# Graph layer that gathers, mixes and sums neighbour features per node

A Trainium2 kernel in raw Bass, and a series of changes to it. Each change is traced through the code, then its result is given.

A prologue over 13 chunks of up to four 128-row tiles normalises `x`, runs the first matmuls, and leaves a gather table of 140-word node rows and a bf16 copy of the products in `parts`. The main part walks `SLOTS` on the scalar, vector and tensor engines in the same order, through stages 0 to 5. Destinations below `D0` are summed with count matrices, 49 units in each of stages 1 to 5, in banks 3 to 6; the others go through 398 gather groups, which Pool fetches into `ring`, the vector engine turns into `eq` and `mask`, the tensor engine sums in banks 0 and 7, and `add_group` accumulates in `acc`. If `flag` is set, a general path runs as well before the output matmuls. Hand-written semaphores such as `group_summed`, `masks_ready`, `added` and `unit_done` give all cross-engine order.

## The inputs

The reference program's inputs, by name, type and shape:

~~~text
x: float32 [6250, 128]
src: int32 [200000]
dst: int32 [200000]
L0_gnn_W1: float32 [128, 128]
L0_gnn_b1: float32 [128]
L0_gnn_WA: float32 [128, 128]
L0_gnn_WB: float32 [4, 128]
L0_gnn_W2: float32 [128, 256]
L0_gnn_b2: float32 [128]
~~~

## The kernel

This version passes the check below. Parts that the changes do not touch are left out, as marked.

~~~python
import concourse.bass as bass
from concourse import mybir
from contextlib import ExitStack
P = 128
N = 6250
E = 200000
D = 128
MIX = 4
PL = MIX + 1
SPL = 3
NT = -(-N // P)
NCH = -(-NT // 4)
EARLY = 10
AHEAD = 6
CBUFS = 3
NN = NT * P
ET = 1568
GP = 112
GC = ET // GP
PAD_DST = 1 << 20
EPS = 1e-5
RSQRT_BITS = 0x5F3759DF
EDGE = [0, 100, 400, 698, 996, 1294, 1536]
K = len(EDGE) - 1
WIDE = [EDGE[k + 1] - EDGE[k] for k in range(K)]
FROM = [0, 191, 388, 516, 617, 705]
TO = [204, 404, 528, 630, 717, 781]
GSZ = [6, 3, 2, 2, 2, 1]
CWS = [10, 10, 10, 10, 10, 8]
CW = max(CWS)
S = K - 1
LOWEST = EDGE[2]
PITCH = [max(WIDE[2::2]), LOWEST]
SW = max(WIDE[2:])
GROUPS = [(TO[k] - FROM[k]) // GSZ[k] for k in range(K)]
ORDER = list(range(K - 1, -1, -1))
TILE0 = {k: sum(TO[j] - FROM[j] for j in ORDER[:ORDER.index(k)]) for k in ORDER}
GROUP0 = {k: sum(GROUPS[j] for j in ORDER[:ORDER.index(k)]) for k in ORDER}
CTT = sum(TO[k] - FROM[k] for k in range(K))
CGG = sum(GROUPS)
EXACT = 256
GUARD = 8192.0
D0 = EDGE[K]
DT = D0 // P
G0 = 768
G1 = 1564
G = 2
W = 24
TG = G1 - G0
NG = TG // G
NA = N - D0 + W
R = 10
ROW = 140
TP = 2 * (D + MIX)
NP = 1 + SPL * MIX
SLOT = PL * W
EV = MIX + 2
EV_LAST = 2 * MIX
EV_BANK = [2, 4, 5, 6]
MB = 4
EB = 6
HA = 6
HB = 4
LEAD = 16
CROW = LEAD + SPL * MIX * D
CB = 4
AB = 7
NAB = NT // AB
WROWS = MIX * SPL
PRE = 30
GATHERS = [36, 68, 76, 76, 76, 66]
LOW_GROUPS = [0, 14, 13, 7, 0, 0]
assert sum(GATHERS) == NG and len(GATHERS) == S + 1 and DT * P == D0
assert sum(LOW_GROUPS) == GROUPS[0] and len(LOW_GROUPS) == S + 1
GPS = 4
U = GPS * G
STEPS = ET // U
NGG = ET // G
PASSES = -(-N // W)
NACC = N + W
MS = 3
class Count:
    def __init__(self, chunk, index, number, first):
        self.chunk = chunk
        self.index = index
        self.number = number
        self.first = first
        self.size = GSZ[chunk]
        self.key = TILE0[chunk] + GSZ[chunk] * index
class Slot:
    def __init__(self, stage, at, unit, gathers, counts):
        self.stage = stage
        self.at = at
        self.unit = unit
        self.gathers = gathers
        self.counts = counts
def share(n, q, slots):
    return range(n * q // slots, n * (q + 1) // slots) if 0 <= q < slots else range(0)
def weave(a, b):
    at = [((i + 0.5) / len(part), n, x) for n, part in enumerate((a, b)) for i, x in enumerate(part)]
    return [x for _, _, x in sorted(at)]
# ... lines 102 to 122 left out
SLOTS = schedule()
KEYS = [c.key + t for slot in SLOTS for c in slot.counts for t in range(c.size)]
BUILT = [sum(len(slot.counts) for slot in SLOTS if slot.stage < s) for s in range(S + 1)]
def half(k):
    return k % 2 if k else 1
def first_column(k):
    return EDGE[1] if k % 2 else 0
def moving(k):
    return (0, LOWEST) if k == 1 else (first_column(k), first_column(k) + WIDE[k])
def sum_columns(k):
    n = moving(k)[1] - moving(k)[0]
    banks = MIX if k == 1 else 2
    return [(m, n // banks * m, n // banks * (m + 1)) for m in range(banks)]
def gnn_kernel(nc, x, src_e, dst_e, dst_g, w1t, b1, wat, wbt, w2t, b2, out):
# ... lines 137 to 141 left out
    ALU = mybir.AluOpType
    ACT = mybir.ActivationFunctionType
    AX = mybir.AxisListType
    ctx = ExitStack()
    with ctx:
        def sb(name, shape, dt=f32):
            return ctx.enter_context(nc.sbuf_tensor(name, shape, dt))
        def sem(name):
            return ctx.enter_context(nc.semaphore(name))
        def dram(name, shape, dt=f32):
            return nc.dram_tensor(name, shape, dt, kind="Internal").ap()
# ... lines 153 to 161 left out
        HALF = NT * PITCH[0] // 2
        ACC0 = HALF + NT * PITCH[1] // 2
        big = sb("big", [P, ACC0 + PL * NA])
        def at(first, size):
            return big[:, first:first + size]
        counts = [at(b * HALF, NT * PITCH[b] // 2).bitcast(bf16).rearrange("p (a n) -> p a n", n=PITCH[b]) for b in (0, 1)]
        acc = at(ACC0, PL * NA).rearrange("p (m n) -> p m n", m=PL)
        dn = at(0, MIX * D0).rearrange("p (m n) -> p m n", m=MIX)
        assert MIX * D0 <= HALF and NT * D <= ACC0 - HALF
        QW = 3104 + R * ROW + CTT + -(-CTT // 2) + HA * NT * CW // 2 + MIX * SW
        q = sb("q", [P, QW])
        cbuf = q[:, 0:CB * CROW // 2].bitcast(bf16).rearrange("p (b x) -> p b x", b=CB)
        RING0 = CB * CROW // 2
        ring = q[:, RING0:RING0 + R * ROW].rearrange("p (s d) -> p s d", d=ROW)
        ring_b = q[:, RING0:RING0 + R * ROW].bitcast(bf16).rearrange("p (s d) -> p s d", d=2 * ROW)
        KEY0 = RING0 + R * ROW
        nkey_b = q[:, KEY0:KEY0 + CTT]
        KA_WORDS = -(-CTT // 2)
        key_a = q[:, KEY0 + CTT:KEY0 + CTT + KA_WORDS].bitcast(f16)
        HOT0 = KEY0 + CTT + KA_WORDS
        hot_a = q[:, HOT0:HOT0 + HA * NT * CW // 2].bitcast(bf16).rearrange("p (s n) -> p s n", s=HA)
        STAGE0 = HOT0 + HA * NT * CW // 2
        stage = q[:, STAGE0:STAGE0 + MIX * SW].rearrange("p (m n) -> p m n", m=MIX)
        sstage = sb("sstage", [NP, LOWEST])
        src_g = sb("src_g", [P, TG], i32)
# ... lines 187 to 208 left out
        def pro(first, size):
            return at(first, size)
# ... lines 211 to 228 left out
        TAIL = [CBUFS * 4 * MIX * D, CBUFS * 4 * CROW // 2, 2 * 4 * ROW, 32, GC * P]
# ... lines 230 to 239 left out
        EARLY_ZERO = [ACC0, TAIL0 - 2 * GC]
        LAST = range(NCH - CBUFS, NCH)
        ZEROED = 3 + 2 * CBUFS
# ... lines 243 to 255 left out
        FR = max(CGG, NG)
# ... lines 257 to 286 left out
        ps = ctx.enter_context(nc.psum_tensor("ps", [P, 8, 512], f32))
        XQ = [0, 4, 16, 32, NT]
        XP = len(XQ) - 1
# ... lines 290 to 329 left out
        part_lo = sem("part_lo")
        parts_stored = [sem(f"parts_stored{i}") for i in range(CBUFS)]
        row_stored = [sem(f"row_stored{i}") for i in range(2)]
        own_ready = sem("own_ready")
        own_added = sem("own_added")
        own_stored = sem("own_stored")
        own_loaded = [sem(f"own_loaded{i}") for i in range(4)]
        gathered = [sem(f"gathered{i}") for i in range(R)]
        eq_ready = sem("eq_ready")
        masks_ready = sem("masks_ready")
        group_summed = sem("group_summed")
        added = sem("added")
        hot_a_ready = sem("hot_a_ready")
        off_ready = sem("off_ready")
        hot_b_ready = sem("hot_b_ready")
        counted = sem("counted")
        counts_added = sem("counts_added")
        cbuf_loaded = [sem(f"cbuf_loaded{i}") for i in range(CB)]
        unit_done = sem("unit_done")
# ... lines 349 to 382 left out
        GBANKS = (0, 7, 1)
        def group_psum(g, c0, c1):
            first = SLOT * (g % 2)
            return ps[:, GBANKS[g // 2 % 2], first + c0:first + c1]
        block = ctx.enter_context(nc.Block())
        def tiles(c):
            return range(4 * c, min(4 * c + 4, NT))
        def cols(c):
            return slice(512 * c, 512 * c + P * len(tiles(c)))
        def x_part(c):
            return next(i for i in range(XP) if 4 * c < XQ[i + 1])
        ETILES = [(a, min(a + 4, DT)) for a in range(0, DT, 4)] + [(a, min(a + 4, NT)) for a in range(DT, NT, 4)]
        NE = len(ETILES)
        NDENSE = -(-DT // 4)
        def agg(c, m0, m1):
            a0, a1 = ETILES[c]
            if c < NDENSE:
                return dn[:, m0:m1, P * a0:P * a1]
            return acc[:, m0:m1, P * a0 - D0:P * a1 - D0]
        def general_path(eng, step):
            eng.wait_ge(general_ready, 1)
            widest = eng.value_load(span[0:1, 0:1], min_val=0, max_val=N)
            with eng.Fori(0, PASSES) as w:
                with eng.If(widest >= w * W):
                    with eng.Fori(0, STEPS) as i:
                        step(i, w * STEPS + i)
        def flagged(eng):
            eng.wait_ge(flag_ready, 1)
            return eng.value_load(flag[0:1, 0:1], min_val=0, max_val=1)
        def count_wait(k):
            if k == 0:
                return 1
            r = (K - 1 - k) // 2
            return (1 if k % 2 == (K - 1) % 2 else NAB) + NAB * r
        @block.sync
        def _(sp):
# ... lines 419 to 436 left out
            for c in range(NCH + 3):
# ... lines 438 to 446 left out
                if c >= 3:
# ... lines 448 to 451 left out
                    sp.dma_start(parts[:, 4 * b:4 * b + k, :], c3[:, b % CBUFS, 0:k, :])\
                        .then_inc(parts_stored[b % CBUFS], 16)
            sp.wait_ge(keys_ready, 1)
            for u in range(S * NT):
                s, a = 1 + u // NT, u % NT
                if s == 1 and a % 4 == 0:
                    c = a // 4
                    sp.wait_ge(parts_stored[c % CBUFS], 16 * (c // CBUFS + 1))
                if u >= CB:
                    sp.wait_ge(unit_done, u - CB + 1)
                sp.dma_start(cbuf[:, u % CB, :], parts[:, a, :]).then_inc(cbuf_loaded[u % CB], 16)
                if s >= 2 and a == 4:
                    k = K + 1 - s
                    sp.wait_ge(evacuated, EV * (s - 1))
                    sp.dma_start(dense_d[:, :, EDGE[k]:EDGE[k + 1]], stage[:, :, 0:WIDE[k]]).then_inc(dense_stored, 16)
                    sp.dma_start(sums_d[:, EDGE[k]:EDGE[k + 1]], sstage[:, 0:WIDE[k]]).then_inc(dense_stored, 16)
                if s == S and a == 18:
                    sp.wait_ge(counted, CTT)
                    sp.wait_ge(hot_b_ready, -(-CTT // HB))
                    sp.dma_start(tmin_r, bounds[0:1, :]).then_inc(rows_loaded, 16)
                    sp.dma_start(tmax_r, bounds[1:2, :]).then_inc(rows_loaded, 16)
# ... lines 473 to 482 left out
            sp.wait_ge(evacuated, EV * (S - 1) + EV_LAST)
            sp.dma_start(sums_d[:, 0:LOWEST], sstage[:, 0:LOWEST]).then_inc(dense_stored, 16)
            with sp.If(flagged(sp) >= 1):
                sp.wait_ge(unit_done, S * NT)
                sp.wait_ge(added, NG)
                sp.wait_ge(dn_loaded, 16 * (S - 1))
                sp.wait_ge(dense_stored, 32 * (S - 1) + 16)
                sp.dma_start(src_a, src_e).then_inc(ld_general, 16)
                sp.dma_start(dloc_a.bitcast(i32), dst_e).then_inc(ld_general, 16)
                sp.dma_start(tmin_a, bounds[0:1, :].to_broadcast([P, ET])).then_inc(ld_general, 16)
                sp.dma_start(tmax_a, bounds[1:2, :]).then_inc(ld_general, 16)
                sp.wait_ge(general_gelu, MIX)
                sp.dma_start(dense_d, acc_g[:, 0:MIX, 0:D0]).then_inc(general_stored, 16)
                sp.dma_start(rest_d, acc_g[:, :, D0:NACC]).then_inc(general_stored, 16)
                sp.dma_start(sums_d[:, 0:D0], acc_g[0:NP, MIX, 0:D0]).then_inc(general_stored, 16)
                sp.wait_ge(general_stored, 48)
                sp.dma_start(dn, dense_d).then_inc(general_loaded, 16)
                sp.dma_start(acc, rest_d).then_inc(general_loaded, 16)
                sp.wait_ge(general_loaded, 32)
            sp.wait_ge(edges_done, 1)
            sp.wait_ge(dn_loaded, 16 * (S - 1))
            sp.wait_ge(dense_stored, 32 * (S - 1) + 16)
            sp.dma_start(sums_d[:, D0:NN], acc[0:NP, MIX, 0:NN - D0]).then_inc(sums_stored, 16)
            sp.sem_inc(edges_done, 1)
            sp.wait_ge(sums_stored, 16)
            sp.dma_start(sums_n, sums_d.rearrange("r (p a) -> p r a", a=NT)).then_inc(sums_loaded, 16)
            sp.wait_ge(unit_done, S * NT)
            sp.wait_ge(own_stored, 16 * NCH)
            for i in range(4):
                a = slice(16 * i, min(16 * i + 16, NT))
                sp.dma_start(x_own[:, a, :], own[:, a, :]).then_inc(own_loaded[i], 16)
            sp.dma_start(w2a_sb, w2t[:, 0, :]).then_inc(ld_w2a, 16)
# ... lines 515 to 526 left out
        def _(pool):
            pool.memset(ident, 0.0).then_inc(consts, 1)
            pool.iota(iota[:, :], [[1, W]], base=0, channel_multiplier=0,
                      allow_small_or_imprecise_dtypes=True).then_inc(consts, 1)
            pool.iota(iota_a[:, :], [[1, NT * CW]], base=0, channel_multiplier=0,
                      allow_small_or_imprecise_dtypes=True).then_inc(consts, 1)
            pool.iota(iota_b[:, :], [[1, P]], base=0, channel_multiplier=0,
                      allow_small_or_imprecise_dtypes=True).then_inc(consts, 1)
            pool.wait_ge(consts, 4)
            pool.affine_select(out=ident, in_=ident, compare_op=ALU.not_equal, fill=1.0,
                               base=0, pattern=[[-1, P]], channel_multiplier=1).then_inc(consts, 1)
            pool.memset(ones[:, :], 1.0).then_inc(consts, 1)
            pool.memset(zero[:, :], 0.0).then_inc(consts, 1)
            for k in range(K + 1):
                pool.memset(edge_t[:, k:k + 1], float(EDGE[k])).then_inc(smalls, 1)
# ... lines 542 to 545 left out
            pool.memset(shifts[:, 1:2], P.bit_length() - 1).then_inc(smalls, 1)
            pool.memset(row_b[:, :, :, TP:2 * ROW], 0.0).then_inc(row_set, 1)
            pool.memset(c3[:, :, :, 0:LEAD], 0.0).then_inc(row_set, 1)
            pool.wait_ge(row_set, 2)
            pool.memset(row_b[:, :, :, TP:TP + 1], 1.0).then_inc(row_set, 1)
            pool.memset(big[:, EARLY_ZERO[0]:EARLY_ZERO[1]], 0.0).then_inc(early_zeroed, 1)
            pool.wait_ge(ld_b2, 16)
            pool.wait_ge(row_set, 3)
            for c in range(NCH + 4):
                if c < NCH:
                    k = len(tiles(c))
                    pool.wait_ge(z_ready, c + 1)
                    pool.tensor_tensor(x_sb[:, 4 * c:4 * c + k, :], x_sb[:, 4 * c:4 * c + k, :],
                                       b2_sb[:, None, :].to_broadcast([P, k, D]), ALU.add).then_inc(b2_added, 1)
                if c >= 4:
                    b = c - 4
# ... lines 562 to 564 left out
                    def part(s):
                        return row_b[:, b % 2, 0:k, TP + 1 + MIX * s:TP + 1 + MIX * (s + 1)]
# ... lines 567 to 578 left out
                    if b >= CBUFS:
                        pool.wait_ge(part_lo, b - CBUFS + 1)
                    pool.tensor_tensor(cf[:, b % CBUFS, 0:k, :, :],
                                       row[:, b % 2, 0:k, None, 0:D].to_broadcast([P, k, MIX, D]),
                                       row[:, b % 2, 0:k, D:D + MIX][:, :, :, None].to_broadcast([P, k, MIX, D]),
                                       ALU.mult).then_inc(products_made, 1)
            pool.wait_ge(row_stored[0], 16 * ((NCH + 1) // 2))
            pool.wait_ge(row_stored[1], 16 * (NCH // 2))
            pool.wait_ge(ld_src_g, 16)
            pool.wait_ge(keys_ready, 1)
            for t in range(TG):
                if t >= R and t % G == 0:
                    pool.wait_ge(group_summed, (t - R) // G + 1)
                pool.indirect_dma_start(
                    out=ring[:, t % R, :], out_offset=None, in_=table,
                    in_offset=bass.IndirectOffsetOnAxis(ap=src_g[:, t:t + 1], axis=0),
                ).then_inc(gathered[t % R], 16)
            with pool.If(flagged(pool) >= 1):
                def step(i, n):
                    for j in range(GPS):
                        pool.wait_ge(idx_ready, GPS * n + j + 1)
                        pool.nop(nofuse=True)
                        for s in range(G * j, G * j + G):
                            pool.indirect_dma_start(
                                out=ring[:, s, :], out_offset=None, in_=table,
                                in_offset=bass.IndirectOffsetOnAxis(ap=idx[:, s:s + 1], axis=0),
                            ).then_inc(gathered[s], 16)
                general_path(pool, step)
            pool.wait_ge(edges_done, 2)
            pool.memset(unit, 0.0).then_inc(chosen, 1)
            pool.memset(choose[:, :, :], 1.0).then_inc(chosen, 1)
            pool.wait_ge(chosen, 2)
            pool.affine_select(out=unit, in_=unit, compare_op=ALU.not_equal, fill=1.0,
                               base=0, pattern=[[-1, P]], channel_multiplier=1).then_inc(chosen, 1)
# ... lines 613 to 621 left out
        def _(act):
            def normalise(c):
                act.wait_ge(stats_ready, x_part(c) + 1)
                if c >= 2:
                    act.wait_ge(zt_ready, c - 1)
                for j, a in enumerate(tiles(c)):
                    last = nc.scalar.activation(z[c % 2][:, j, :], x_sb[:, a, :], ACT.Identity,
                                                scale=rstd[:, a:a + 1], bias=mv[:, a, 0:1])
                last.then_inc(z_ready, 1)
            def clear(b, a0, a1, c0=0):
                rows = at(b * HALF + a0 * PITCH[b] // 2, (a1 - a0) * PITCH[b] // 2)
                rows = rows.rearrange("p (a n) -> p a n", n=PITCH[b] // 2)[:, :, c0 // 2:]
                nc.scalar.activation(rows, zero_w[:, 0:1, None].to_broadcast([P, a1 - a0, (PITCH[b] - c0) // 2]),
                                     ACT.Copy).then_inc(counts_clear[b], 1)
            def wipe(first, size):
                nc.scalar.activation(at(first, size), zero_w[:, 0:1].to_broadcast([P, size]),
                                     ACT.Copy).then_inc(late_zeroed, 1)
            normalise(0)
            act.wait_ge(ld_w, 80)
            for c in range(NCH + 6):
                if c + 1 < NCH:
                    normalise(c + 1)
                if c < NCH:
                    k = P * len(tiles(c))
                    act.wait_ge(zt_ready, c + 1)
                    if c >= 2:
                        act.wait_ge(h_ready, c - 1)
                    nc.scalar.activation(hn[c % 2][:, 0:k], ps[:, c % 2, 0:k], ACT.Relu).then_inc(hn_ready, 1)
                if 1 <= c < NCH + 1:
                    b = c - 1
# ... lines 652 to 657 left out
                if 2 <= c < NCH + 2:
# ... lines 659 to 661 left out
                    if b >= 2:
                        act.wait_ge(own_ready, b - 1)
                    nc.scalar.activation(gu[b % 2][:, 0:k], ps[:, 3, 0:k], ACT.Gelu).then_inc(gu_ready, 1)
                    nc.scalar.activation(gh[b % 2][:, 0:k], ht[b % 3][:, 0:k], ACT.Gelu).then_inc(gh_ready, 1)
                if 3 <= c < NCH + 3:
                    b = c - 3
                    k = len(tiles(b))
                    act.wait_ge(rows_ready, b + 1)
                    if b >= 2:
                        act.wait_ge(row_stored[b % 2], 16 * (b // 2))
                        act.wait_ge(products_made, b - 1)
                    nc.scalar.activation(row[:, b % 2, 0:k, 0:D],
                                         ps[:, 4 + b % 2, 0:P * k].rearrange("p (a d) -> p a d", d=D),
                                         ACT.Copy).then_inc(h_copied, 1)
                if c == NCH + 2:
                    act.wait_ge(consts, 7)
                    act.wait_ge(own_ready, NCH)
                    act.wait_ge(b2_added, NCH)
                    act.wait_ge(stats_ready, XP)
                    clear(1, 0, NT)
                if 5 <= c < NCH + 5:
                    b = c - 5
                    k = len(tiles(b))
                    act.wait_ge(products_made, b + 1)
                    act.wait_ge(row_set, 3)
                    if b >= CBUFS:
                        act.wait_ge(parts_stored[b % CBUFS], 16 * (b // CBUFS))
                    nc.scalar.activation(c3[:, b % CBUFS, 0:k, LEAD:LEAD + MIX * D],
                                         cf[:, b % CBUFS, 0:k, :, :].rearrange("p a m d -> p a (m d)"),
# ... lines 691 to 700 left out
            wipe(t0[3], TAIL[3] + TAIL[4])
            act.wait_ge(row_stored[0], 16 * ((NCH + 1) // 2))
            act.wait_ge(row_stored[1], 16 * (NCH // 2))
            act.wait_ge(products_made, NCH)
            wipe(t0[2], TAIL[2])
            for b in LAST:
                act.wait_ge(parts_stored[b % CBUFS], 16 * (b // CBUFS + 1))
                wipe(t0[1] + b % CBUFS * C3_WORDS, C3_WORDS)
            act.wait_ge(keys_ready, 1)
            batches = -(-CTT // HB)
            def hot_batch(b):
                n = min(HB, CTT - HB * b)
                if b >= 2:
                    act.wait_ge(counted, HB * (b - 1))
                for i in range(n):
                    t = KEYS[HB * b + i]
                    last = nc.scalar.activation(hot_b[:, b % 2, i, :], iota_b[:, :], ACT.Abs, bias=nkey_b[:, t:t + 1])
                last.then_inc(off_ready, 1)
                act.wait_ge(off_ready, b + 1)
                nc.scalar.activation(hot_b[:, b % 2, 0:n, :], hot_b[:, b % 2, 0:n, :], ACT.Relu,
                                     bias=ones[:, :], scale=-1.0).then_inc(hot_b_ready, 1)
            def evacuate(b, to):
                n = moving(b)[1] - moving(b)[0]
                for m in range(MIX):
                    nc.scalar.activation(to[:, m, 0:n], ps[:, 3 + m, 0:n], ACT.Gelu).then_inc(evacuated, 1)
                    for _, c0, c1 in sum_columns(b)[m:m + 1]:
                        nc.scalar.activation(sstage[:, c0:c1], ps[0:NP, 3 + m, n:n + c1 - c0],
                                             ACT.Copy).then_inc(evacuated, 1)
# ... lines 729 to 734 left out
            for i, slot in enumerate(SLOTS):
                s = slot.stage
                k = K - s
                if s >= 2 and slot.at == 0:
                    b = k + 1
                    act.wait_ge(unit_done, NT * (s - 1))
                    if s >= 3:
                        act.wait_ge(dense_stored, 32 * (s - 2))
                        act.wait_ge(sums_checked, s - 2)
                    evacuate(b, stage)
                    if b >= 3:
                        clear(b % 2, NT - AB, NT, first_column(b))
                while made < batches and first_slot[made] <= i + 2:
                    hot_batch(made)
                    made += 1
                if s == 0 and slot.at % 4 == 1 and slot.at // 4 < NAB:
                    if slot.at == 1:
                        act.wait_ge(own_stored, 16 * NCH)
                    clear(0, AB * (slot.at // 4), AB * (slot.at // 4) + AB)
                if s >= 1 and k >= 3 and slot.at % AB == 2 and slot.at > AB:
                    a1 = AB * (slot.at // AB)
                    act.wait_ge(unit_done, NT * (s - 1) + a1)
                    clear(k % 2, a1 - AB, a1, first_column(k))
            act.wait_ge(unit_done, NT * S)
            act.wait_ge(dense_stored, 32 * (S - 1))
            act.wait_ge(sums_checked, S - 1)
            evacuate(1, dn)
            with act.If(flagged(act) >= 1):
                def step(i, n):
                    for j in range(GPS):
                        act.wait_ge(group_summed, GPS * n + (NG - GPS) + j + 1)
                        nc.scalar.activation(idx[:, G * j:G * j + G], src_a[:, bass.ds(U * i + G * j, G)],
                                             ACT.Copy).then_inc(idx_ready, 1)
# ... lines 768 to 770 left out
                for m in range(MIX):
                    nc.scalar.activation(acc_g[:, m, 0:D0], acc_g[:, m, 0:D0], ACT.Gelu).then_inc(general_gelu, 1)
            act.wait_ge(edges_done, 2)
            ahead = AHEAD
# ... lines 775 to 795 left out
        def _(v):
            link_count = [0]
            def link(ins):
                ins.then_inc(dve, 1)
                link_count[0] += 1
            def chained():
                v.wait_ge(dve, link_count[0])
            def moments(a0, a1):
                part = x_part(a0 // 4)
                v.wait_ge(ld_x[part], 16)
                for a in range(a0, a1):
                    link(nc.vector.bn_stats(stats[:, a, :], x_sb[:, a, :]))
                chained()
                for a in range(a0, a1):
                    link(nc.vector.bn_aggr(mv[:, a, :], stats[:, a, :]))
# ... lines 811 to 861 left out
            def gather_keys():
                link(nc.vector.tensor_reduce(low_g, tmin_b[:, G0:G1].rearrange("p (j t) -> p j t", t=G),
                                             axis=AX.X, op=ALU.min))
                chained()
                link(nc.vector.tensor_scalar_max(low_g, low_g, float(D0)))
                chained()
                link(nc.vector.tensor_tensor(dloc_g[:, :].rearrange("p (j t) -> p j t", t=G),
                                             dst_r[:, G0:G1].rearrange("p (j t) -> p j t", t=G),
                                             low_g[:, :, None].to_broadcast([P, NG, G]), ALU.subtract))
                link(nc.vector.tensor_scalar_add(base_g[:, :], low_g[0:1, :], -float(D0)))
# ... lines 872 to 876 left out
            for c in range(NCH + 6):
# ... lines 878 to 895 left out
                if c == 6 + K:
                    chained()
                    nc.vector.memset(done[:, :], 0.0).then_inc(keys_ready, 1)
                if 3 <= c < NCH + 3:
                    b = c - 3
                    k = len(tiles(b))
                    v.wait_ge(rows_ready, b + 1)
                    if b >= 2:
                        v.wait_ge(row_stored[b % 2], 16 * (b // 2))
                        v.wait_ge(products_made, b - 1)
                    nc.vector.tensor_copy(row[:, b % 2, 0:k, D:D + MIX],
                                          ps[:, 6, 0:MIX * k].rearrange("p (a m) -> p a m", m=MIX))\
# ... lines 908 to 913 left out
                if c >= 6:
# ... lines 915 to 921 left out
                    if b in LAST:
                        v.wait_ge(part_lo, b + 1)
                        nc.vector.memset(cf[:, b % CBUFS, :, :, :], 0.0).then_inc(late_zeroed, 1)
                if 5 <= c < NCH + 5:
                    b = c - 5
                    k = len(tiles(b))
                    v.wait_ge(part_hi, b + 1)
                    v.wait_ge(t_split, b + 1)
                    nc.vector.tensor_copy(c3[:, b % CBUFS, 0:k, 0:NP],
                                          row_b[:, b % 2, 0:k, TP:TP + NP]).then_inc(t_in_parts, 1)
                    nc.vector.tensor_tensor(cf[:, b % CBUFS, 0:k, :, :], cf[:, b % CBUFS, 0:k, :, :],
                                            c3[:, b % CBUFS, 0:k, LEAD:LEAD + MIX * D]
                                            .rearrange("p a (m d) -> p a m d", m=MIX),
                                            ALU.subtract).then_inc(rest_made, 1)
            v.wait_ge(early_zeroed, 1)
            v.wait_ge(consts, 7)
            regs_g = [nc.vector.alloc_register(f"start_g{i}") for i in range(6)]
            regs_c = [nc.vector.alloc_register(f"start_c{i}") for i in range(4)]
            starts_g, starts_c = {}, {}
            def column(reg, cell, largest):
                v.load([reg], cell)
                return v.snap(reg, min_val=0, max_val=largest)
            def make_eq(g):
                if g >= EB:
                    v.wait_ge(group_summed, g - EB + 2)
                nc.vector.tensor_tensor(eq[:, g % EB:g % EB + 2, :, :].rearrange("p g t w -> p (g t) w"),
                                        iota_b[:, None, 0:W].to_broadcast([P, 2 * G, W]),
                                        dloc_g[:, G * g:G * g + 2 * G][:, :, None].to_broadcast([P, 2 * G, W]),
                                        ALU.is_equal).then_inc(eq_ready, 2)
            def make_mask(g):
                s = G * g % R
                for t in range(G):
                    v.wait_ge(gathered[s + t], 16 * (G * g // R + 1))
                if g >= MB:
                    v.wait_ge(group_summed, g - MB + 1)
                v.wait_ge(eq_ready, g + 1)
                nc.vector.tensor_tensor(mask[:, g % MB, :, :, :],
                                        eq[:, g % EB, :, None, :].to_broadcast([P, G, MIX, W]),
                                        ring[:, s:s + G, D:D + MIX][:, :, :, None].to_broadcast([P, G, MIX, W]),
                                        ALU.mult).then_inc(masks_ready, 1)
            def add_group(g):
                v.wait_ge(group_summed, min(g + 2 - g % 2, NG))
                if g == 0:
                    v.wait_ge(late_zeroed, ZEROED)
                else:
                    v.wait_ge(added, g)
                to = acc[:, :, bass.ds(starts_g.pop(g), W)]
                nc.vector.tensor_tensor(to, to, group_psum(g, 0, SLOT)
                                        .rearrange("p (m w) -> p m w", w=W), ALU.add).then_inc(added, 1)
            def add_counts(c):
                k = c.chunk
                v.wait_ge(counted, c.first + c.size)
                if c.index == 0:
                    v.wait_ge(counts_clear[half(k)], count_wait(k))
                if c.number > 0:
                    v.wait_ge(counts_added, c.number)
                w = CWS[k]
                to = counts[half(k)][:, :, first_column(k):first_column(k) + WIDE[k]]
                to = to[:, :, bass.ds(starts_c.pop(c.number), w)]
                nc.vector.tensor_tensor(to, to, ps[:, 1 + c.number % 2, 0:NT * w].rearrange("p (a w) -> p a w", w=w),
                                        ALU.add).then_inc(counts_added, 1)
            def hots(c):
                n = NT * CWS[c.chunk]
                for t in range(c.size):
                    ct = c.first + t
                    if ct >= HA:
                        v.wait_ge(counted, ct - HA + 1)
                    nc.vector.tensor_scalar(hot_a[:, ct % HA, 0:n], iota_a[:, 0:n], key_a[:, c.key + t:c.key + t + 1],
                                            None, ALU.is_equal).then_inc(hot_a_ready, 1)
# ... lines 991 to 1034 left out
            for slot in SLOTS:
                s = slot.stage
                if s >= 2 and slot.at == 1:
                    b = K - s + 1
                    v.wait_ge(evacuated, EV * (s - 1))
                    nc.vector.tensor_reduce(smax[:, b:b + 1], sstage[0:1, 0:WIDE[b]], axis=AX.X, op=ALU.max)\
                        .then_inc(sums_checked, 1)
                if s == S and slot.at % 2 == 0 and slot.at // 2 < NAB:
                    i = slot.at // 2
                    v.wait_ge(counts_added, CGG)
                    nc.vector.tensor_reduce(most_p[:, i:i + 1], counts[1][:, AB * i:AB * i + AB, :], axis=AX.XY,
                                            op=ALU.max).then_inc(most_ready, 1)
                if s == S and slot.at == 2 * NAB:
                    v.wait_ge(most_ready, NAB)
                    nc.vector.tensor_reduce(most_p[:, NAB:NAB + 1], most_p[:, 0:NAB], axis=AX.X, op=ALU.max)\
                        .then_inc(most_ready, 1)
                for g in slot.gathers:
                    starts_g[g] = column(regs_g[g % 6], base_g[:, g:g + 1], N - D0)
                    if g % 2 == 1 and g + 1 < NG:
                        make_eq(g + 1)
# ... lines 1055 to 1081 left out
            with v.If(flagged(v) >= 1):
                v.wait_ge(unit_done, S * NT)
                v.wait_ge(evacuated, EV * (S - 1) + EV_LAST)
                v.wait_ge(dn_loaded, 16 * (S - 1))
                v.wait_ge(added, NG)
                nc.vector.memset(big[:, 0:PL * NACC], 0.0).then_inc(cleared, 1)
                v.wait_ge(ld_general, 64)
# ... lines 1089 to 1109 left out
                            def add(j):
                                v.wait_ge(group_summed, GPS * n + NG + j + 1)
                                v.wait_ge(added, GPS * n + NG + j)
                                to = acc_g[:, :, bass.ds(starts[j], W)]
                                nc.vector.tensor_tensor(to, to, ps[:, GBANKS[j % MS], 0:SLOT]
                                                        .rearrange("p (m w) -> p m w", w=W), ALU.add)\
                                    .then_inc(added, 1)
# ... lines 1117 to 1175 left out
        def _(pe):
            pe.wait_ge(consts, 7)
            pe.wait_ge(ld_w, 80)
            for c in range(NCH + 3):
# ... lines 1180 to 1202 left out
                if c >= 3:
# ... lines 1204 to 1212 left out
                    for j in range(k):
                        last = nc.tensor.matmul(ps[:, 6, MIX * j:MIX * j + MIX], gu[b % 2][:, P * j:P * j + P],
                                                wb_sb[:, :], start=True, stop=True)
                    last.then_inc(rows_ready, 1)
                    if b > 0:
                        pe.wait_ge(own_added, b)
                    pe.wait_ge(gh_ready, b + 1)
                    for j in range(k):
                        last = nc.tensor.matmul(ps[:, 7, P * j:P * j + P], gh[b % 2][:, P * j:P * j + P], w2b_sb,
                                                start=True, stop=True)
                    last.then_inc(own_ready, 1)
            pe.wait_ge(hn_ready, NCH)
            pe.wait_ge(ht_ready, NCH)
            pe.wait_ge(gu_ready, NCH)
            pe.wait_ge(h_copied, NCH)
            pe.wait_ge(t_copied, NCH)
            pe.wait_ge(own_added, NCH)
            for g in range(4):
                nc.tensor.matmul(group_psum(g, 0, SLOT), zero[:, :], zero[:, 0:SLOT], start=True, stop=True)
            def sum_group(o, b, e, s):
                for t in range(G):
                    nc.tensor.matmul(o[:, 0:MIX * W], ring[:, s + t, 0:D], mask[:, b, t, :, :],
                                     start=(t == 0), stop=(t == G - 1))
                for t in range(G):
                    last = nc.tensor.matmul(o[0:NP, MIX * W:SLOT], ring_b[:, s + t, TP:TP + NP],
                                            eq[:, e, t, :], start=(t == 0), stop=(t == G - 1))
                last.then_inc(group_summed, 1)
            def fill(bank):
                nc.tensor.matmul(ps[:, 3 + bank, :], zero[:, :], zero[:, None, :].to_broadcast([P, 4, P]),
                                 start=True, stop=True)
            for slot in SLOTS:
                s = slot.stage
                if s == 0:
                    fill(0)
                for g in slot.gathers:
                    pe.wait_ge(masks_ready, g + 1)
                    if g >= 4 and g % 2 == 0:
                        pe.wait_ge(added, g - 2)
                    sum_group(group_psum(g, 0, SLOT), g % MB, g % EB, G * g % R)
                for c in slot.counts:
                    n = NT * CWS[c.chunk]
                    if c.number >= 2:
                        pe.wait_ge(counts_added, c.number - 1)
                    for t in range(c.size):
                        ct = c.first + t
                        pe.wait_ge(hot_a_ready, ct + 1)
                        pe.wait_ge(hot_b_ready, ct // HB + 1)
                        nc.tensor.matmul(ps[:, 1 + c.number % 2, 0:n], hot_b[:, ct // HB % 2, ct % HB, :],
# ... lines 1261 to 1264 left out
                if s >= 1:
# ... lines 1266 to 1274 left out
                    for m in range(MIX):
                        if a == 0 and s >= 2:
                            pe.wait_ge(evacuated, EV * (s - 2) + EV_BANK[m])
                        for part in range(SPL):
# ... lines 1279 to 1281 left out
                            if m in sums and part == 0:
                                d0, d1 = sums[m]
                                nc.tensor.matmul(ps[:, 3 + m, n:n + d1 - d0], c[:, 0:P],
                                                 counts[k % 2][:, a, c0 + d0:c0 + d1], start=False, stop=False)
                    last.then_inc(unit_done, 1)
            with pe.If(flagged(pe) >= 1):
                def step(i, n):
                    for j in range(GPS):
                        pe.wait_ge(masks_ready, GPS * n + NG + j + 1)
                        sum_group(ps[:, GBANKS[j % MS], 0:SLOT], j % MS, j % MS, G * j)
                general_path(pe, step)
            pe.wait_ge(weights_loaded, 16)
            pe.wait_ge(ld_w2a, 16)
            pe.wait_ge(chosen, 5)
            pe.wait_ge(edges_done, 2)
            for c in range(NE + 2):
                if c < NE:
                    a0, a1 = ETILES[c]
                    for h in range(2):
# ... lines 1301 to 1303 left out
                        for b in range(2):
                            last = nc.tensor.matmul(ps[:, 2 * (t % 3) + b, 0:P * (a1 - a0)], choose[:, 2 * h + b, :],
                                                    weights[:, P * a0:P * a1], start=True, stop=True)
                        last.then_inc(spread, 1)
                if c >= 2:
                    b = c - 2
# ... lines 1310 to 1317 left out
                    for j in range(a1 - a0):
                        last = nc.tensor.matmul(ps[:, 6 + b % 2, P * j:P * j + P], fa[b % 2][:, P * j:P * j + P],
                                                w2a_sb, start=False, stop=(j == a1 - a0 - 1))
                    last.then_inc(out_ready, 1)
_OUT = "out_dram"
def kernel(x, src, dst, L0_gnn_W1, L0_gnn_b1, L0_gnn_WA, L0_gnn_WB, L0_gnn_W2, L0_gnn_b2):
# ... lines 1324 to 1327 left out
    def by_partition(a):
        return _np.ascontiguousarray(a.reshape(-1, P, *a.shape[1:]).swapaxes(0, 1))
# ... lines 1330 to 1346 left out
    for name, a in laid_out.items():
        arrays[f"in_{name}"] = a = _np.ascontiguousarray(a)
        args.append(nc.dram_tensor(f"in_{name}", a.shape, _mybir.dt.from_np(a.dtype), kind="ExternalInput").ap())
    out = nc.dram_tensor(_OUT, (P, NT, D), _mybir.dt.float32, kind="ExternalOutput").ap()
# ... lines 1351 to 1354 left out
~~~

## The check

Each version is built for the chip and then run in the instruction-level simulator with its race detector on. The run must end, and the outputs must be finite and agree with the reference within bounds. A version can fail by a data race (a PSUM bank conflict among them), a semaphore race, a deadlock, NaN or inf, wrong values, a read of memory that it has not written, or a refusal by the build. The simulator fills memory that was never written with NaN and refuses most reads of bytes that still belong to an earlier tile.

## Change 1, to the kernel above

~~~diff
--- before.py
+++ after.py
@@ -1229,10 +1229,11 @@
             pe.wait_ge(own_added, NCH)
             for g in range(4):
                 nc.tensor.matmul(group_psum(g, 0, SLOT), zero[:, :], zero[:, 0:SLOT], start=True, stop=True)
-            def sum_group(o, b, e, s):
+            def sum_products(o, b, s):
                 for t in range(G):
                     nc.tensor.matmul(o[:, 0:MIX * W], ring[:, s + t, 0:D], mask[:, b, t, :, :],
                                      start=(t == 0), stop=(t == G - 1))
+            def sum_factors(o, e, s):
                 for t in range(G):
                     last = nc.tensor.matmul(o[0:NP, MIX * W:SLOT], ring_b[:, s + t, TP:TP + NP],
                                             eq[:, e, t, :], start=(t == 0), stop=(t == G - 1))
@@ -1248,7 +1249,9 @@
                     pe.wait_ge(masks_ready, g + 1)
                     if g >= 4 and g % 2 == 0:
                         pe.wait_ge(added, g - 2)
-                    sum_group(group_psum(g, 0, SLOT), g % MB, g % EB, G * g % R)
+                    sum_products(group_psum(g, 0, SLOT), g % MB, G * g % R)
+                    for f in range(g - 1 if g % 2 else g, g + 1) if g % 2 or g == NG - 1 else ():
+                        sum_factors(group_psum(f, 0, SLOT), f % EB, G * f % R)
                 for c in slot.counts:
                     n = NT * CWS[c.chunk]
                     if c.number >= 2:
@@ -1288,7 +1291,8 @@
                 def step(i, n):
                     for j in range(GPS):
                         pe.wait_ge(masks_ready, GPS * n + NG + j + 1)
-                        sum_group(ps[:, GBANKS[j % MS], 0:SLOT], j % MS, j % MS, G * j)
+                        sum_products(ps[:, GBANKS[j % MS], 0:SLOT], j % MS, G * j)
+                        sum_factors(ps[:, GBANKS[j % MS], 0:SLOT], j % MS, G * j)
                 general_path(pe, step)
             pe.wait_ge(weights_loaded, 16)
             pe.wait_ge(ld_w2a, 16)
~~~

The change splits `sum_group` into `sum_products` and `sum_factors`, and in the main loop issues both groups' factor matmuls after the pair's second product matmuls. Two things are to be checked: whether each group's columns in the shared bank keep their finished sums through the other matmuls' `start` flags, and whether no engine needs an even group's `group_summed` increment before the odd group can run.

An even group owns columns 0 to 119 of its bank and the odd group 120 to 239. The new order is two products for the even group, two for the odd, two factor matmuls for the even, two for the odd. Each pair is `start` at t = 0 and accumulate at t = 1, with nothing between them. The Trainium skill's PSUM page states that a starting matmul clears the written-bits of the bank in the quadrants it writes, but not the data. No `start` falls inside an open pair, so finished columns keep their sums. Matmuls issued between the two groups go to other banks: counts to 1 and 2, units and `fill` to 3 to 6.

`group_summed` now stays at 2i until group 2i+1 has run, then rises by two. For that pair, Pool's gathers ask for at most 2i-3, `make_mask` for at most 2i-2, and `make_eq(2i)` for 2i-4. `make_eq(2i+2)`, issued at the odd group, asks for 2i-2. `add_group` already asks for the whole pair, `g + 2 - g % 2`.

All but the adds are met by earlier pairs, and the adds follow the pair. `NG` is 398, so the last group is odd and no even one is stranded.

Verdict: it passes the check.

Result: the version passed the check.

## Change 2, to the kernel above

This one passes the check and is taken as given; a later change starts from it.

~~~diff
--- before.py
+++ after.py
@@ -49,8 +49,9 @@
 TG = G1 - G0
 NG = TG // G
 NA = N - D0 + W
-R = 10
+R = 8
 ROW = 140
+PITCH_R = 196
 TP = 2 * (D + MIX)
 NP = 1 + SPL * MIX
 SLOT = PL * W
@@ -58,7 +59,7 @@
 EV_LAST = 2 * MIX
 EV_BANK = [2, 4, 5, 6]
 MB = 4
-EB = 6
+EB = 4
 HA = 6
 HB = 4
 LEAD = 16
@@ -590,7 +591,7 @@
                 if t >= R and t % G == 0:
                     pool.wait_ge(group_summed, (t - R) // G + 1)
                 pool.indirect_dma_start(
-                    out=ring[:, t % R, :], out_offset=None, in_=table,
+                    out=ring[:, t % R, 0:ROW], out_offset=None, in_=table,
                     in_offset=bass.IndirectOffsetOnAxis(ap=src_g[:, t:t + 1], axis=0),
                 ).then_inc(gathered[t % R], 16)
             with pool.If(flagged(pool) >= 1):
@@ -600,7 +601,7 @@
                         pool.nop(nofuse=True)
                         for s in range(G * j, G * j + G):
                             pool.indirect_dma_start(
-                                out=ring[:, s, :], out_offset=None, in_=table,
+                                out=ring[:, s, 0:ROW], out_offset=None, in_=table,
                                 in_offset=bass.IndirectOffsetOnAxis(ap=idx[:, s:s + 1], axis=0),
                             ).then_inc(gathered[s], 16)
                 general_path(pool, step)
@@ -674,7 +675,7 @@
                                          ps[:, 4 + b % 2, 0:P * k].rearrange("p (a d) -> p a d", d=D),
                                          ACT.Copy).then_inc(h_copied, 1)
                 if c == NCH + 2:
-                    act.wait_ge(consts, 7)
+                    act.wait_ge(consts, 6)
                     act.wait_ge(own_ready, NCH)
                     act.wait_ge(b2_added, NCH)
                     act.wait_ge(stats_ready, XP)
~~~

## Change 3, on top of change 2

~~~diff
--- before.py
+++ after.py
@@ -51,14 +51,14 @@
 NA = N - D0 + W
 R = 8
 ROW = 140
-PITCH_R = 196
+PITCH_R = 198
 TP = 2 * (D + MIX)
 NP = 1 + SPL * MIX
 SLOT = PL * W
 EV = MIX + 2
 EV_LAST = 2 * MIX
 EV_BANK = [2, 4, 5, 6]
-MB = 4
+MB = 3
 EB = 4
 HA = 6
 HB = 4
@@ -169,13 +169,13 @@
         acc = at(ACC0, PL * NA).rearrange("p (m n) -> p m n", m=PL)
         dn = at(0, MIX * D0).rearrange("p (m n) -> p m n", m=MIX)
         assert MIX * D0 <= HALF and NT * D <= ACC0 - HALF
-        QW = 3104 + R * ROW + CTT + -(-CTT // 2) + HA * NT * CW // 2 + MIX * SW
+        QW = 3104 + R * PITCH_R + CTT + -(-CTT // 2) + HA * NT * CW // 2 + MIX * SW
         q = sb("q", [P, QW])
         cbuf = q[:, 0:CB * CROW // 2].bitcast(bf16).rearrange("p (b x) -> p b x", b=CB)
         RING0 = CB * CROW // 2
-        ring = q[:, RING0:RING0 + R * ROW].rearrange("p (s d) -> p s d", d=ROW)
-        ring_b = q[:, RING0:RING0 + R * ROW].bitcast(bf16).rearrange("p (s d) -> p s d", d=2 * ROW)
-        KEY0 = RING0 + R * ROW
+        ring = q[:, RING0:RING0 + R * PITCH_R].rearrange("p (s d) -> p s d", d=PITCH_R)
+        ring_b = q[:, RING0:RING0 + R * PITCH_R].bitcast(bf16).rearrange("p (s d) -> p s d", d=2 * PITCH_R)
+        KEY0 = RING0 + R * PITCH_R
         nkey_b = q[:, KEY0:KEY0 + CTT]
         KA_WORDS = -(-CTT // 2)
         key_a = q[:, KEY0 + CTT:KEY0 + CTT + KA_WORDS].bitcast(f16)
@@ -337,6 +337,7 @@
         own_loaded = [sem(f"own_loaded{i}") for i in range(4)]
         gathered = [sem(f"gathered{i}") for i in range(R)]
         eq_ready = sem("eq_ready")
+        ring_padded = sem("ring_padded")
         masks_ready = sem("masks_ready")
         group_summed = sem("group_summed")
         added = sem("added")
@@ -587,6 +588,7 @@
             pool.wait_ge(row_stored[1], 16 * (NCH // 2))
             pool.wait_ge(ld_src_g, 16)
             pool.wait_ge(keys_ready, 1)
+            pool.memset(ring[:, :, ROW:PITCH_R], 0.0).then_inc(ring_padded, 1)
             for t in range(TG):
                 if t >= R and t % G == 0:
                     pool.wait_ge(group_summed, (t - R) // G + 1)
@@ -675,7 +677,7 @@
                                          ps[:, 4 + b % 2, 0:P * k].rearrange("p (a d) -> p a d", d=D),
                                          ACT.Copy).then_inc(h_copied, 1)
                 if c == NCH + 2:
-                    act.wait_ge(consts, 6)
+                    act.wait_ge(consts, 7)
                     act.wait_ge(own_ready, NCH)
                     act.wait_ge(b2_added, NCH)
                     act.wait_ge(stats_ready, XP)
@@ -1228,6 +1230,7 @@
             pe.wait_ge(h_copied, NCH)
             pe.wait_ge(t_copied, NCH)
             pe.wait_ge(own_added, NCH)
+            pe.wait_ge(ring_padded, 1)
             for g in range(4):
                 nc.tensor.matmul(group_psum(g, 0, SLOT), zero[:, :], zero[:, 0:SLOT], start=True, stop=True)
             def sum_group(o, b, e, s):
@@ -1235,7 +1238,7 @@
                     nc.tensor.matmul(o[:, 0:MIX * W], ring[:, s + t, 0:D], mask[:, b, t, :, :],
                                      start=(t == 0), stop=(t == G - 1))
                 for t in range(G):
-                    last = nc.tensor.matmul(o[0:NP, MIX * W:SLOT], ring_b[:, s + t, TP:TP + NP],
+                    last = nc.tensor.matmul(o[:, MIX * W:SLOT], ring_b[:, s + t, TP:TP + P],
                                             eq[:, e, t, :], start=(t == 0), stop=(t == G - 1))
                 last.then_inc(group_summed, 1)
             def fill(bank):
~~~

The change pitches `ring` at 198 words with zeroed padding, sets `MB` to 3, restores the `consts` wait to 7, and widens the factor matmul to `P` columns and partitions. Two things are to be checked: whether all columns in `TP:TP + P` are written and finite whenever `sum_group` reads them, on both paths, and whether three `mask` slots are reused only after `group_summed` covers their readers.

`TP` is 264, so `TP:TP + P` ends at bf16 column 392, word 196 of a 198-word slot. Words 132 to 139 come with the gathered row: Pool set `row_b` from `TP` on to zero, then 1.0 at `TP`, then the split parts. Words 140 to 197 are zeroed by the `ring` memset in all eight slots. Both gathers write `0:ROW`, so they never touch the padding, and the general path's U = 8 slots are the same eight.

`pe.wait_ge(ring_padded, 1)` stands before the first `sum_group` in the tensor engine's program, hence before the general path's as well. The columns past `NP` are zero, so partitions 13 to 127 of the factor block receive zeros, and 0 to 12 the same sums as before.

With `MB` at 3, `make_mask(g)` waits for `group_summed` at g-2, which covers group g-3, the previous user of slot g % 3. Group g-3 needs `added` at g-5 when even; if it is odd, group g-4 needs g-6. Loading `regs_g[g % 6]` replaces the start of g-6, whose add was issued before, so there is no circle. The general path's `j % MS` stays within slots 0 to 2.

Verdict: it passes the check.

Result: the version passed the check.

## Change 4, to the kernel above

~~~diff
--- before.py
+++ after.py
@@ -52,6 +52,8 @@
 R = 10
 ROW = 140
 TP = 2 * (D + MIX)
+TS = 2 * ROW - P
+SR = TP - TS
 NP = 1 + SPL * MIX
 SLOT = PL * W
 EV = MIX + 2
@@ -494,7 +496,7 @@
                 sp.wait_ge(general_gelu, MIX)
                 sp.dma_start(dense_d, acc_g[:, 0:MIX, 0:D0]).then_inc(general_stored, 16)
                 sp.dma_start(rest_d, acc_g[:, :, D0:NACC]).then_inc(general_stored, 16)
-                sp.dma_start(sums_d[:, 0:D0], acc_g[0:NP, MIX, 0:D0]).then_inc(general_stored, 16)
+                sp.dma_start(sums_d[:, 0:D0], acc_g[SR:SR + NP, MIX, 0:D0]).then_inc(general_stored, 16)
                 sp.wait_ge(general_stored, 48)
                 sp.dma_start(dn, dense_d).then_inc(general_loaded, 16)
                 sp.dma_start(acc, rest_d).then_inc(general_loaded, 16)
@@ -502,7 +504,7 @@
             sp.wait_ge(edges_done, 1)
             sp.wait_ge(dn_loaded, 16 * (S - 1))
             sp.wait_ge(dense_stored, 32 * (S - 1) + 16)
-            sp.dma_start(sums_d[:, D0:NN], acc[0:NP, MIX, 0:NN - D0]).then_inc(sums_stored, 16)
+            sp.dma_start(sums_d[:, D0:NN], acc[SR:SR + NP, MIX, 0:NN - D0]).then_inc(sums_stored, 16)
             sp.sem_inc(edges_done, 1)
             sp.wait_ge(sums_stored, 16)
             sp.dma_start(sums_n, sums_d.rearrange("r (p a) -> p r a", a=NT)).then_inc(sums_loaded, 16)
@@ -1234,7 +1236,7 @@
                     nc.tensor.matmul(o[:, 0:MIX * W], ring[:, s + t, 0:D], mask[:, b, t, :, :],
                                      start=(t == 0), stop=(t == G - 1))
                 for t in range(G):
-                    last = nc.tensor.matmul(o[0:NP, MIX * W:SLOT], ring_b[:, s + t, TP:TP + NP],
+                    last = nc.tensor.matmul(o[:, MIX * W:SLOT], ring_b[:, s + t, TS:TS + P],
                                             eq[:, e, t, :], start=(t == 0), stop=(t == G - 1))
                 last.then_inc(group_summed, 1)
             def fill(bank):
~~~

The change makes the factor matmul read the last `P` bf16 columns of a `ring` row, write all partitions, and has two stores take the sums from partition `SR`. Two things are to be checked: whether row data reinterpreted as bf16 affects only partitions whose sums never reach an output, and whether every reader of these sums in `acc` and `acc_g` uses rows `SR:SR + NP`.

`TS` is 280 - 128 = 152 and `SR` is 112. The stationary operand `ring_b[:, s + t, TS:TS + P]` thus takes bf16 columns 152 to 263, which are fp32 words 76 to 131 of the row, before the factors at 264. Words up to 127 are fp32 results that the scalar engine copied from PSUM. The low half of such a word is mantissa bits; read as bf16, its exponent field is all ones for one pattern in 256. One tile holds 56 * 128 = 7168 low halves, about 28 of them with that exponent, and nearly all of those are NaN.

Column 264 lands on partition 112, and the factors fill 112 to 124. Both printed stores from plane `MIX`, of `acc` and of `acc_g`, use `SR:SR + NP`, so the rows taken are the right ones.

The factor matmul nevertheless reads NaN from `q`. NaN times a zero of `eq` is NaN, so the partitions of those columns, all below 112, would become NaN in PSUM and then in `acc`. On a chip each bad column would reach only its own partition and leave the stored rows clean; the check's rule against NaN is broken.

Verdict: it produces NaN or inf.

Result: the version produced NaN or inf.

~~~text
NonfiniteError: q has 32 nan elements, 0.1953125%
~~~
